# A change to a kernel

A Trainium2 kernel in raw Bass. Each change is traced through the code before it is run; then its result is given, and at the end why.

## The inputs

The reference program's inputs, by name, type and shape:

~~~text
x: float32 [4096, 128]
adj: float32 [4096, 4096]
L0_gnn_kernel: float32 [128, 128]
L0_gnn_bias: float32 [128]
L0_gnn_beta: float32 [4096]
L0_ffn_Wr: float32 [128, 64]
L0_ffn_br: float32 [64]
L0_ffn_W1: float32 [64, 128, 256]
L0_ffn_b1: float32 [64, 256]
L0_ffn_W2: float32 [64, 256, 128]
L0_ffn_b2: float32 [64, 128]
~~~

## The kernel

This version passes the check below. Parts that the changes do not touch are left out, as marked.

~~~python
from contextlib import ExitStack
import numpy as np
import concourse.bass as bass
from concourse import mybir
ALU = mybir.AluOpType
ACT = mybir.ActivationFunctionType
AX_X = mybir.AxisListType.X
F32 = mybir.dt.float32
F32R = mybir.dt.float32r
BF16 = mybir.dt.bfloat16
I32 = mybir.dt.int32
U32 = mybir.dt.uint32
P = 128
N = 4096
D = 128
H = 256
E = 64
K = 2
EPS = 1e-5
HC = H // P
TILES = N // P
GT = 4
NT = 2 * GT
GN = GT * P
GROUPS = N // GN
CJ = 4
CHUNKS = TILES // CJ
ROW = D + 4
ANSWER = D
PAD_DMAS = 8
PAD_RUN = 8
PAD_BLOCKS = P // PAD_RUN // PAD_DMAS
PADS = ((0, 0, 1, 0, 1, 0, 0, 1), (0, 1, 0, 1, 1, 1, 1, 0))
EXPERT_ROWS = N
NO_ANSWER = 1 << 20
SKIP = 1 << 21
B1_COL = H + HC * D
B2_COL = B1_COL + HC
WCOLS = B2_COL + 1
QUAD = 4
SLOTS = 8
SP_SLOTS = 4
BUFS, DEEP = 2, 4
EARLY = 2 * SLOTS
REST_CAP = N * K // P + E
OCTETS = (EARLY + REST_CAP) // SLOTS
SPLIT = 7
FIRST_SPLITS = (5, 6)
PARTS = 3
RING = 5
BATCHES = ((4, 4), (8, 4), (12, 8), (20, 8), (28, 4), (0, 4))
X_BEFORE = (1, 3, 4, 6)
OUT_CH = 4
OUT_STEPS = TILES // OUT_CH
def batch_of(j):
    return next(b for b, (first, count) in enumerate(BATCHES) if first <= j < first + count)
def half_made(b):
    return sum(count // 2 for _, count in BATCHES[:b])
def dve_half(b):
    first, count = BATCHES[b]
    return range(first, first + count // 2)
def act_half(b):
    first, count = BATCHES[b]
    return range(first + count // 2, first + count)
def z_made(j):
    b = batch_of(j)
    if j in dve_half(b):
        return "dve", half_made(b) + j - dve_half(b)[0] + 1
    return "act", half_made(b) + j - act_half(b)[0] + 1
def chunk_order(g):
    return [k for k in range(CHUNKS) if k != g] + [g]
def chunk_no(g, k):
    return g * CHUNKS + k
def is_split(g, k):
    return k < SPLIT if g > 0 else k in FIRST_SPLITS
def split_no(g, k):
    return len(FIRST_SPLITS) + (g - 1) * SPLIT + k if g > 0 else FIRST_SPLITS.index(k)
def chunk_of_split(m):
    if m < len(FIRST_SPLITS):
        return chunk_no(0, FIRST_SPLITS[m])
    m -= len(FIRST_SPLITS)
    return chunk_no(m // SPLIT + 1, m % SPLIT)
def slot_of(g, k):
    return chunk_no(g, k) % RING
def landed(g, k):
    return 16 * (chunk_no(g, k) // RING + 1)
def all_scattered(g):
    return (g // 2 + 1) * GT * K * 16
def lone_wait(eng, semaphore, value, passed):
    eng.wait_ge(semaphore, value)
    eng.sem_inc(passed, 1)
class Steps:
    def __init__(self, eng, sem):
        self.eng, self.sem, self.n = eng, sem, 0
    def after(self, instruction):
        instruction.then_inc(self.sem, 1)
        self.n += 1
        self.eng.wait_ge(self.sem, self.n)
def program(nc, x, adj_t, gnn_w, gnn_b, beta, wr, br, w_pack, out):
    rows = nc.dram_tensor("dispatched_rows", [E * EXPERT_ROWS, ROW], F32).ap()
    y_tok = nc.dram_tensor("expert_answers", [N * K, D], F32).ap()
    with ExitStack() as ctx:
        def sb(name, shape, dt=F32):
            return ctx.enter_context(nc.sbuf_tensor(name, shape, dt))
        def sem(name):
            return ctx.enter_context(nc.semaphore(name))
        def psum(name, cols):
            return ctx.enter_context(nc.psum_tensor(name, [P, cols], F32))
# ... lines 109 to 117 left out
        wrow_ps = spare_bank
        early_ps = spare_bank
        xt_ps = [rank_bank, spare_bank]
        up_ps = agg_ps
# ... lines 122 to 132 left out
        gnn_b_sb = sb("gnn_b_sb", [P, D])
        wr_sb = sb("wr_sb", [P, E])
        br_sb = sb("br_sb", [P, E])
        beta_sb = sb("beta_sb", [P, TILES])
        ident = sb("ident", [P, P])
        last_row = sb("last_row", [P, P])
        before = sb("before", [P, P], BF16)
        ones_b = sb("ones_b", [P, P], BF16)
        ones_f = sb("ones_f", [P, P])
        iota_e = sb("iota_e", [P, E])
        iota_back = sb("iota_back", [P, 1])
        iota_part = sb("iota_part", [P, 1])
        answer_tab = sb("answer_tab", [P, TILES, K])
        eps_sb = sb("eps_sb", [P, 1])
        pad_rows = sb("pad_rows", [P, PAD_RUN * ROW])
        stats = sb("stats", [P, NT, 6])
        mv = sb("mv", [P, NT, 2])
        stats0 = sb("stats0", [P, 2, NT, 6])
        mv0 = sb("mv0", [P, TILES, 2])
# ... lines 152 to 175 left out
        spare = sb("spare", [P, E])
# ... lines 177 to 182 left out
        own_spare = sb("own_spare", [P, E])
        in_use, expert, first, latest, wanted, taken_row, start_row, again = (
            sb(name, [P, 1])[:] for name in ("in_use", "expert", "first", "latest", "wanted", "taken_row", "start_row", "again"))
# ... lines 186 to 192 left out
        handled = sb("handled", [P, E])
        own_handled = sb("own_handled", [P, E])
        held = sb("held", [P, 1])[:]
        base = sb("base", [P, 1])[:]
# ... lines 197 to 199 left out
        def in_ring(cols, pattern, **sizes):
            nonlocal taken
            taken += cols
            assert taken <= RING * CJ * GN
            return ring[:, taken - cols:taken].rearrange(pattern, **sizes)
        w_sb = in_ring(SLOTS * WCOLS, "p (s c) -> p s c", s=SLOTS)
# ... lines 206 to 248 left out
        rank_done = sem("rank_done")
        diff_ready = sem("diff_ready")
        ex_ready = sem("ex_ready")
        slots_ready = sem("slots_ready")
        scattered = [sem(f"scattered{b}") for b in range(2)]
        early_total_done = sem("early_total_done")
        early_list_ready = sem("early_list_ready")
        early_list_turned = sem("early_list_turned")
        early_table_ready = sem("early_table_ready")
        total_done = sem("total_done")
        list_ready = sem("list_ready")
        list_turned = sem("list_turned")
        table_ready = sem("table_ready")
        skip_ready = sem("skip_ready")
        tile_in = [sem(f"tile_in{s}") for s in range(SLOTS)]
        x_turned = sem("x_turned")
        xt_ready = sem("xt_ready")
        up_done = sem("up_done")
        h_ready = sem("h_ready")
# ... lines 268 to 275 left out
        def quads_in_use(eng):
            return eng.value_load(table[1:2, 0:1], min_val=REST_CAP // 2 // QUAD, max_val=(EARLY + REST_CAP) // QUAD)
        def load_starts(engine, starts, first, tiles):
            return nc.values_load_multi_w_load_instructions(
                starts[0:1, bass.ds(first, tiles)], engines=[engine], min_val=0, max_val=E * EXPERT_ROWS - P)[1]
        def wait_scattered_before_last(eng):
            eng.wait_ge(scattered[GROUPS % 2], all_scattered(GROUPS - 2))
            eng.wait_ge(scattered[(GROUPS - 1) % 2], all_scattered(GROUPS - 3))
        def wait_all_scattered(eng):
            eng.wait_ge(scattered[GROUPS % 2], all_scattered(GROUPS - 2))
            eng.wait_ge(scattered[(GROUPS - 1) % 2], all_scattered(GROUPS - 1))
        def load_weights(eng, start, s):
            eng.dma_start(w_sb[:, s], w_pack[bass.ds(start // EXPERT_ROWS, 1)].rearrange("a p c -> (a p) c")).then_inc(tile_in[s], 16)
        def load_rows(eng, start, s):
            eng.dma_start(xin[:, s], rows[bass.ds(start, P), :]).then_inc(tile_in[s], 16)
        def load_tile(eng, start, s):
            load_weights(eng, start, s)
            load_rows(eng, start, s)
        def ahead(eng, turn, half, quads, steps):
            start, end = half * QUAD, half * QUAD + QUAD
            alike = end - max(distance for distance, _ in steps)
            def run(tiles, with_next):
                for s in tiles:
                    for distance, step in steps:
                        n = s + distance
                        if n < end or with_next:
                            if n < SLOTS:
                                step(turn, n)
                            else:
                                step(turn + 1, n - SLOTS)
            run(range(start, alike), False)
            if quads is None:
                run(range(alike, end), True)
            else:
                with eng.If(turn * 2 + (half + 1) < quads):
                    run(range(alike, end), True)
                with eng.If(turn * 2 + (half + 1) >= quads):
                    run(range(alike, end), False)
        SP, ACTIVATION = mybir.EngineType.SP, mybir.EngineType.Activation
        def group(g):
            return slice(g * GT, g * GT + GT)
        block = ctx.enter_context(nc.Block())
        @block.sync
        def _(sp):
            x_tiles = x.rearrange("(p t) f -> p t f", p=P)
            def load_x(b):
                first, count = BATCHES[b]
                sp.dma_start(x_sb[:, first:first + count], x_tiles[:, first:first + count]).then_inc(x_in[b], 16)
            load_x(0)
            def load_chunk(g, k):
                before_n = chunk_no(g, k) - RING
                if before_n >= 0:
                    before_g, before_k = before_n // CHUNKS, before_n % CHUNKS
                    if is_split(before_g, before_k):
                        sp.wait_ge(lo_ready, split_no(before_g, before_k) + 1)
                    else:
                        sp.wait_ge(chunk_used, before_n + 1)
                s = slot_of(g, k)
                sp.dma_start(adj_sb[:, s], adj_t[g, chunk_order(g)[k]]).then_inc(adj_in[s], 16)
            for k in range(CHUNKS):
                load_chunk(0, k)
# ... lines 337 to 339 left out
                if k == 1:
                    sp.wait_ge(bias_zero, 1)
                    sp.dma_start(gnn_w_sb[:], gnn_w).then_inc(params_in, 16)
                    sp.dma_start(beta_sb[:], beta).then_inc(params_in, 16)
                    sp.dma_start(gnn_b_sb[P - 1:P, :], gnn_b.partition_broadcast(1)).then_inc(params_in, 16)
                    sp.dma_start(wr_sb[:], wr).then_inc(params_in, 16)
                    sp.dma_start(br_sb[:], br.partition_broadcast(P)).then_inc(params_in, 16)
            sp.wait_ge(consts, 1)
            blocks = rows.rearrange("(e s r) c -> e s (r c)", e=E, r=PAD_RUN)
            padded = 0
            for g in range(1, GROUPS):
                for k in range(CHUNKS):
                    load_chunk(g, k)
                    for _ in range(PADS[g - 1][k] if g <= len(PADS) else 0):
                        start = padded // PAD_BLOCKS % 2 * E
                        sp.dma_start(blocks[:, padded:padded + PAD_BLOCKS],
                                     pad_rows[start:start + E, None, :].to_broadcast([E, PAD_BLOCKS, PAD_RUN * ROW])).then_inc(prefilled, 16)
                        padded += PAD_BLOCKS
            assert padded == P // PAD_RUN
            def next_tile(start, turn, s):
                sp.wait_ge(down_done, turn * SLOTS + (s + 1 + DEEP))
                load_tile(sp, start, s)
            sp.wait_ge(early_table_ready, 1)
            starts = load_starts(SP, early_table, 0, SP_SLOTS)
            for s in range(SP_SLOTS):
                load_weights(sp, starts[s], s)
            wait_scattered_before_last(sp)
            for s in range(SP_SLOTS):
                load_rows(sp, starts[s], s)
            starts = load_starts(SP, early_table, SLOTS, SP_SLOTS)
            for s in range(SP_SLOTS):
                next_tile(starts[s], 0, s)
            sp.wait_ge(table_ready, 1)
            quads = quads_in_use(sp)
            wait_all_scattered(sp)
            with sp.Fori(1, OCTETS - 1) as turn:
                with sp.If(turn * 2 + 2 < quads):
                    starts = load_starts(SP, table, turn * SLOTS + (SLOTS - EARLY), SP_SLOTS)
                    for s in range(QUAD):
                        next_tile(starts[s], turn, s)
                    with sp.If(turn * 2 + 3 < quads):
                        for s in range(QUAD, SP_SLOTS):
                            next_tile(starts[s], turn, s)
            for s in range(SLOTS):
                sp.wait_ge(y_out[s], ((quads + (1 if s < QUAD else 0)) // 2) * 16)
            answers = y_tok.rearrange("(p t k) f -> p t k f", p=P, k=K)
            for c in range(OUT_STEPS):
                sp.dma_start(y_in[:, c * OUT_CH:(c + 1) * OUT_CH], answers[:, c * OUT_CH:(c + 1) * OUT_CH]).then_inc(y_back[c], 16)
            for c in range(OUT_STEPS):
                sp.wait_ge(o_ready, c + 1)
                sp.dma_start(out.rearrange("(p t) f -> p t f", p=P)[:, c * OUT_CH:(c + 1) * OUT_CH],
                             x_sb[:, c * OUT_CH:(c + 1) * OUT_CH]).then_inc(stored, 16)
            sp.wait_ge(stored, 16 * OUT_STEPS)
        @block.gpsimd
        def _(pool):
# ... lines 395 to 398 left out
            pool.memset(gnn_b_sb[:], 0.0).then_inc(bias_zero, 1)
            pool.memset(ident[:], 0.0)
            pool.memset(last_row[:], 0.0)
            pool.memset(before[:], 0.0)
            pool.memset(ones_f[:], 1.0)
            pool.memset(seen[:], 0.0)
            own.after(pool.memset(payload[:, :, :, :, ANSWER + 1:ROW], 0.0))
            pool.affine_select(out=ident[:], in_=ident[:], compare_op=ALU.not_equal, fill=1.0, base=0,
                               pattern=[[-1, P]], channel_multiplier=1)
            pool.affine_select(out=last_row[:], in_=last_row[:], compare_op=ALU.not_equal, fill=1.0, base=1 - P,
                               pattern=[[0, P]], channel_multiplier=1)
            pool.affine_select(out=before[:], in_=before[:], compare_op=ALU.is_ge, fill=1.0, base=0,
                               pattern=[[-1, P]], channel_multiplier=1)
            pool.iota(iota_e[:], [[1, E]], base=0, channel_multiplier=0, allow_small_or_imprecise_dtypes=True)
            pool.iota(iota_back[:], [[0, 1]], base=-P, channel_multiplier=1, allow_small_or_imprecise_dtypes=True)
            pool.iota(iota_part[:], [[0, 1]], base=0, channel_multiplier=1, allow_small_or_imprecise_dtypes=True)
            pool.iota(answer_tab[:], [[K, TILES], [1, K]], base=0, channel_multiplier=TILES * K,
                      allow_small_or_imprecise_dtypes=True)
            own.after(pool.memset(pad_rows[:], 0.0))
            pool.memset(pad_rows[:].rearrange("p (r c) -> p r c", r=PAD_RUN)[:, :, ANSWER:ANSWER + 1], float(NO_ANSWER))
            own.after(pool.tensor_copy(gnn_wd[:, D:D + 1], last_row[:, 0:1]))
            pool.sem_inc(consts, 1)
            def low_z(b):
                first, count = BATCHES[b]
                pool.wait_ge(z_hi_ready, b + 1)
                for t in range(first, first + count, GT):
                    quad = slice(t, t + GT)
                    pool.tensor_tensor(z_lo[:, quad, :], z_sb[:, quad, :], z_hi[:, quad, :].bitcast(F32),
                                       ALU.subtract).then_inc(z_lo_ready, 1)
            for b in range(len(BATCHES)):
                low_z(b)
            def dispatch(g):
                b = g % 2
                if g >= 2:
                    pool.wait_ge(scattered[b], all_scattered(g - 2))
                own.after(pool.tensor_copy(payload[:, b, :, :, ANSWER], answer_tab[:, group(g), :]))
                pool.wait_ge(mask_ready, g + 1)
                own.after(pool.tensor_tensor(more[:], mask[:, b, 0:2, :], mask[:, b, 2:4, :], ALU.add))
                own.after(pool.tensor_tensor(more[:, 0, :], more[:, 0, :], more[:, 1, :], ALU.add))
                pool.wait_ge(rank_done, g + 1)
                if g == GROUPS - 1:
                    pool.wait_ge(early_total_done, 1)
                pool.tensor_tensor(seen[:], seen[:], more[:, 0, :], ALU.add).then_inc(seen_ready, 1)
                pool.wait_ge(prefilled, 16 * PAD_DMAS)
                pool.wait_ge(z1_ready, g + 1)
                pool.wait_ge(slots_ready, g + 1)
                for t in range(GT):
                    for k in range(K):
                        pool.indirect_dma_start(rows, bass.IndirectOffsetOnAxis(ap=slot[:, b, t, k:k + 1], axis=0),
                                                payload[:, b, t, k, :], None).then_inc(scattered[b], 16)
            for g in range(GROUPS):
                dispatch(g)
            pool.wait_ge(table_ready, 1)
            quads = quads_in_use(pool)
            with pool.Fori(0, OCTETS) as turn:
                for half in range(2):
                    with pool.If(turn * 2 + half < quads):
                        for s in range(half * QUAD, half * QUAD + QUAD):
                            lone_wait(pool, y_ready, turn * SLOTS + (s + 1 + DEEP), passed)
                            pool.indirect_dma_start(y_tok, bass.IndirectOffsetOnAxis(ap=ans[:, s:s + 1], axis=0),
                                                    y_sb[:, s, :], None, bounds_check=N * K - 1,
                                                    oob_is_err=False).then_inc(y_out[s], 16)
        @block.scalar
        def _(act):
# ... lines 463 to 465 left out
            def root_z(b):
                first, count = BATCHES[b]
                act.wait_ge(var0, b + 1)
                nc.scalar.activation(root0[:, first:first + count], mv0[:, first:first + count, 1], ACT.Sqrt,
                                     bias=eps_sb[:]).then_inc(std0, 1)
            def make_z(b):
                act.wait_ge(shift0, b + 1)
                for t in act_half(b):
                    nc.scalar.activation(z_sb[:, t, 0:D - 1], x_sb[:, t, 0:D - 1], ACT.Identity,
                                         bias=shift0_sb[:, t:t + 1], scale=rstd0[:, t:t + 1]).then_inc(z_by_act, 1)
            def high_z(b):
                first, count = BATCHES[b]
                act.wait_ge(z_by_act, half_made(b + 1))
                act.wait_ge(z_by_dve, half_made(b + 1))
                nc.scalar.copy(z_hi[:, first:first + count, :], z_sb[:, first:first + count, :]).then_inc(z_hi_ready, 1)
            root_z(0)
            for b in range(len(BATCHES)):
# ... lines 483 to 486 left out
            def round_chunk(g, k):
                if g == GROUPS:
                    return
                act.wait_ge(adj_in[slot_of(g, k)], landed(g, k))
                m = split_no(g, k)
                if m >= PARTS:
                    act.wait_ge(chunk_used, chunk_of_split(m - PARTS) + 1)
                nc.scalar.copy(high[:, m % PARTS], adj_sb[:, slot_of(g, k)]).then_inc(hi_ready, 1)
            def copy_agg(g):
                act.wait_ge(chunk_used, (g + 1) * CHUNKS)
                nc.scalar.copy(agg_sb[:], agg_ps[g % 2][:]).then_inc(agg_copied, 1)
            def root(g):
                act.wait_ge(var1, g + 1)
                nc.scalar.activation(std[:, 0:GT], mv[:, 0:GT, 1], ACT.Sqrt, bias=eps_sb[:]).then_inc(std1, 1)
            def normalise(g):
                act.wait_ge(shift_ready, g + 1)
                if g >= 2:
                    act.wait_ge(scattered[g % 2], all_scattered(g - 2))
                for t in range(GT):
                    last = nc.scalar.activation(payload[:, g % 2, t, :, 0:D],
                                                x_sb[:, g * GT + t:g * GT + t + 1, :].to_broadcast([P, K, D]), ACT.Identity,
                                                bias=shift[:, t:t + 1], scale=rstd[:, t:t + 1])
                last.then_inc(z1_ready, 1)
            def copy_z1t(g):
                act.wait_ge(z1_turned, g + 1)
                nc.scalar.copy(z1t[:], turn_ps[:]).then_inc(z1t_ready, 1)
            for k in FIRST_SPLITS:
                round_chunk(0, k)
            for k in range(PARTS):
                round_chunk(1, k)
            for g in range(1, GROUPS):
                copy_agg(g - 1)
                round_chunk(g, 3)
                root(g - 1)
                round_chunk(g, 4)
                normalise(g - 1)
                round_chunk(g, 5)
                copy_z1t(g - 1)
                round_chunk(g, 6)
                for k in range(PARTS):
                    round_chunk(g + 1, k)
            copy_agg(GROUPS - 1)
            root(GROUPS - 1)
            normalise(GROUPS - 1)
            copy_z1t(GROUPS - 1)
            act.wait_ge(early_list_turned, 1)
            nc.scalar.copy(early_table[:], early_ps[0:1, E:E + EARLY]).then_inc(early_table_ready, 1)
            act.wait_ge(early_table_ready, 1)
            starts = load_starts(ACTIVATION, early_table, SP_SLOTS, SLOTS - SP_SLOTS)
            for s in range(SP_SLOTS, SLOTS):
                load_weights(act, starts[s - SP_SLOTS], s)
            wait_scattered_before_last(act)
            for s in range(SP_SLOTS, SLOTS):
                load_rows(act, starts[s - SP_SLOTS], s)
            act.wait_ge(diff_ready, 1)
            nc.scalar.activation(ex[:], diff[:], ACT.Exp).then_inc(ex_ready, 1)
            act.sem_inc(y_ready, DEEP)
            def copy_y(turn, s):
                act.wait_ge(down_done, turn * SLOTS + (s + 1 + DEEP))
                nc.scalar.copy(y_sb[:, s, :], down_ps[s % DEEP][:, 0:D]).then_inc(y_ready, 1)
            starts = load_starts(ACTIVATION, early_table, SLOTS + SP_SLOTS, SLOTS - SP_SLOTS)
            for s in range(SLOTS):
                copy_y(0, s)
                if s >= SP_SLOTS:
                    load_tile(act, starts[s - SP_SLOTS], s)
            act.wait_ge(table_ready, 1)
            quads = quads_in_use(act)
            wait_all_scattered(act)
            def copy_octet(turn):
                for half in range(2):
                    with act.If(turn * 2 + half < quads):
                        for s in range(half * QUAD, half * QUAD + QUAD):
                            copy_y(turn, s)
            with act.Fori(1, OCTETS - 1) as turn:
                with act.If(turn * 2 + 3 < quads):
                    starts = load_starts(ACTIVATION, table, turn * SLOTS + (SLOTS + SP_SLOTS - EARLY), SLOTS - SP_SLOTS)
                    for s in range(SLOTS):
                        copy_y(turn, s)
# ... lines 565 to 576 left out
        def _(dve):
            own = Steps(dve, dve_own)
            v = nc.vector
            def spread_x(b):
                first, count = BATCHES[b]
                dve.wait_ge(x_in[b], 16)
                for t in range(count):
                    last = v.bn_stats(stats0[:, b % 2, t, :], x_sb[:, first + t, :])
                own.after(last)
                for t in range(count):
                    last = v.bn_aggr(mv0[:, first + t, :], stats0[:, b % 2, t, :])
                last.then_inc(var0, 1)
            def make_z(b):
                first, count = BATCHES[b]
                tiles = slice(first, first + count)
                dve.wait_ge(std0, b + 1)
                own.after(v.reciprocal(rstd0[:, tiles], root0[:, tiles]))
                v.scalar_tensor_tensor(out=shift0_sb[:, tiles], in0=mv0[:, tiles, 0], scalar=-1.0, in1=rstd0[:, tiles],
                                       op0=ALU.mult, op1=ALU.mult).then_inc(shift0, 1)
                for t in dve_half(b):
                    v.tensor_scalar(z_sb[:, t, 0:D - 1], x_sb[:, t, 0:D - 1], mv0[:, t, 0:1], rstd0[:, t:t + 1],
                                    ALU.subtract, ALU.mult).then_inc(z_by_dve, 1)
            spread_x(0)
            for b in range(len(BATCHES)):
# ... lines 601 to 603 left out
            def low_part(g, k):
                if g == GROUPS:
                    return
                m = split_no(g, k)
                dve.wait_ge(hi_ready, m + 1)
                v.tensor_tensor(low[:, m % PARTS], adj_sb[:, slot_of(g, k)], high[:, m % PARTS].bitcast(F32),
                                ALU.subtract).then_inc(lo_ready, 1)
            def residual(g):
                dve.wait_ge(gnn_done, g + 1)
# ... lines 613 to 624 left out
            def shifts(g):
                dve.wait_ge(std1, g + 1)
                own.after(v.reciprocal(rstd[:, 0:GT], std[:, 0:GT]))
                v.scalar_tensor_tensor(out=shift[:], in0=mv[:, 0:GT, 0], scalar=-1.0, in1=rstd[:, 0:GT],
                                       op0=ALU.mult, op1=ALU.mult).then_inc(shift_ready, 1)
            def add_diag(g):
                k = CHUNKS - 1
                dve.wait_ge(adj_in[slot_of(g, k)], landed(g, k))
                for t in range(GT):
                    own_rows = adj_sb[:, slot_of(g, k), t, t * P:(t + 1) * P]
                    v.scalar_tensor_tensor(out=own_rows, in0=ident[:], scalar=beta_sb[:, g * GT + t:g * GT + t + 1], in1=own_rows,
                                           op0=ALU.mult, op1=ALU.add).then_inc(diag_added, 1)
            def choose(g):
                dve.wait_ge(logits_done, g + 1)
                own.after(v.tensor_tensor(logits[:], logit_ps, br_sb[:, None, :].to_broadcast([P, GT, E]), ALU.add))
                for t in range(GT):
                    last = v.max(top[:, g * GT + t, :], logits[:, t, :])
                own.after(last)
                for t in range(GT):
                    last = v.max_index(top_i[:, t, :], top[:, g * GT + t, :], logits[:, t, :])
                own.after(last)
                own.after(v.tensor_tensor(hot[:], iota_e[:, None, None, :].to_broadcast([P, GT, K, E]),
                                          top_i[:, :, 0:K].to_broadcast([P, GT, K, E]), ALU.is_equal))
                if g > 1:
                    dve.wait_ge(seen_ready, g - 1)
                v.tensor_tensor(mask[:, g % 2], hot[:, :, 0, :], hot[:, :, 1, :], ALU.add).then_inc(mask_ready, 1)
            def place(g):
                dve.wait_ge(rank_done, g + 1)
                for k in range(K):
                    last = v.tensor_tensor(work[:, :, k, :], hot[:, :, k, :], rank_ps, ALU.mult)
                own.after(last)
                own.after(v.tensor_reduce(rank[:], work[:], AX_X, ALU.add))
                v.scalar_tensor_tensor(out=slot[:, g % 2], in0=top_i[:, :, 0:K], scalar=float(EXPERT_ROWS),
                                       in1=rank[:], op0=ALU.mult, op1=ALU.add).then_inc(slots_ready, 1)
            dve.wait_ge(consts, 1)
            dve.wait_ge(wrow_done, 1)
            own.after(v.tensor_tensor(gnn_wd[:, 0:D], gnn_w_sb[:], wrow_ps[:, 0:D], ALU.subtract))
            v.tensor_tensor(gnn_wd[:, 0:D], gnn_wd[:, 0:D], gnn_b_sb[:], ALU.add).then_inc(wd_ready, 1)
            for k in FIRST_SPLITS:
# ... lines 664 to 667 left out
            for g in range(1, GROUPS):
                residual(g - 1)
                low_part(g, 3)
                shifts(g - 1)
                low_part(g, 4)
                low_part(g, 5)
                low_part(g, 6)
                add_diag(g)
                choose(g - 1)
                low_part(g + 1, 0)
                place(g - 1)
                low_part(g + 1, 1)
                low_part(g + 1, 2)
            residual(GROUPS - 1)
            shifts(GROUPS - 1)
            dve.wait_ge(early_total_done, 1)
            own.after(v.tensor_copy(cnt_i[:], early_ps[:, 0:E]))
            own.after(v.tensor_scalar(tiles_i[:], cnt_i[:], 7, None, ALU.logical_shift_right))
            own.after(v.tensor_copy(tiles_f[:], tiles_i[:]))
            own.after(v.tensor_tensor_scan(upto[:], tiles_f[:], ones_f[:, 0:E], 0.0, ALU.add, ALU.mult))
            own.after(v.tensor_scalar(capped[:], upto[:], float(EARLY), None, ALU.min))
            early_total = capped[:, E - 1:E]
            v.tensor_copy(handled[:, 0:1], capped[:, 0:1])
            v.tensor_tensor(handled[:, 1:E], capped[:, 1:E], capped[:, 0:E - 1], ALU.subtract)
            v.tensor_scalar(skip_tab[:, 0:EARLY], iota_e[:, 0:EARLY], early_total, float(SKIP), ALU.is_ge, ALU.mult)
            v.tensor_scalar(past[:], capped[:], iota_part[:], None, ALU.is_le)
            v.tensor_tensor(in_use, iota_part[:], early_total, ALU.is_lt)
            own.after(v.scalar_tensor_tensor(out=lw[:], in0=capped[:], scalar=iota_part[:], in1=capped[:], op0=ALU.is_le, op1=ALU.mult))
            v.tensor_reduce(expert, past[:], AX_X, ALU.add)
            own.after(v.tensor_reduce(first, lw[:], AX_X, ALU.max))
            own.after(v.tensor_scalar(wanted, iota_part[:], first, float(P), ALU.subtract, ALU.mult))
            own.after(v.scalar_tensor_tensor(out=start_row, in0=expert, scalar=float(EXPERT_ROWS), in1=wanted,
                                             op0=ALU.mult, op1=ALU.add))
            v.tensor_copy(early_lst[:, 1:2], in_use)
            v.tensor_tensor(early_lst[:, 0:1], start_row, in_use, ALU.mult).then_inc(early_list_ready, 1)
            choose(GROUPS - 1)
            place(GROUPS - 1)
            v.tensor_tensor(diff[:], top[:, :, 1], top[:, :, 0], ALU.subtract).then_inc(diff_ready, 1)
            dve.wait_ge(total_done, 1)
            v.tensor_scalar(spare[:], last_ps[:, 0:E], float(-P), 0.0, ALU.add, ALU.max)
            own.after(v.tensor_scalar(cnt_i[:], last_ps[:, 0:E], float(P - 1), None, ALU.add))
            own.after(v.tensor_scalar(tiles_i[:], cnt_i[:], 7, None, ALU.logical_shift_right))
            own.after(v.tensor_copy(tiles_f[:], tiles_i[:]))
            own.after(v.tensor_tensor(tiles_f[:], tiles_f[:], handled[:], ALU.subtract))
            own.after(v.tensor_tensor_scan(upto[:], tiles_f[:], ones_f[:, 0:E], 0.0, ALU.add, ALU.mult))
            total = upto[:, E - 1:E]
            v.tensor_scalar(past[:], upto[:], iota_part[:], None, ALU.is_le)
            v.scalar_tensor_tensor(out=lw[:], in0=upto[:], scalar=iota_part[:], in1=upto[:], op0=ALU.is_le, op1=ALU.mult)
            v.tensor_tensor(in_use, iota_part[:], total, ALU.is_lt)
            own.after(v.tensor_scalar(q_i[:, 0:1], total, float(EARLY + QUAD - 1), None, ALU.add))
            v.tensor_scalar(q_i[:, 1:2], q_i[:, 0:1], 2, None, ALU.logical_shift_right)
            own.after(v.tensor_reduce(expert, past[:], AX_X, ALU.add))
            v.tensor_reduce(first, lw[:], AX_X, ALU.max)
            v.scalar_tensor_tensor(out=own_handled[:], in0=iota_e[:], scalar=expert, in1=handled[:], op0=ALU.is_equal, op1=ALU.mult)
            own.after(v.scalar_tensor_tensor(out=own_spare[:], in0=iota_e[:], scalar=expert, in1=spare[:], op0=ALU.is_equal, op1=ALU.mult))
            v.tensor_reduce(latest, own_spare[:], AX_X, ALU.add)
            own.after(v.tensor_reduce(held, own_handled[:], AX_X, ALU.add))
            own.after(v.tensor_tensor(base, first, held, ALU.subtract))
            own.after(v.tensor_scalar(wanted, iota_part[:], base, float(P), ALU.subtract, ALU.mult))
            own.after(v.tensor_tensor(taken_row, wanted, latest, ALU.min))
            own.after(v.scalar_tensor_tensor(out=start_row, in0=expert, scalar=float(EXPERT_ROWS), in1=taken_row,
                                             op0=ALU.mult, op1=ALU.add))
            v.tensor_tensor(lst[:, 0:1], start_row, in_use, ALU.mult)
            v.tensor_copy(lst[:, 1:2], q_i[:, 1:2])
            own.after(v.tensor_tensor(again, wanted, taken_row, ALU.subtract))
            own.after(v.tensor_scalar(again, again, float(-P), in_use, ALU.add, ALU.mult))
            own.after(v.tensor_scalar(again_diag[:], ident[:], again, None, ALU.mult))
            dve.sem_inc(list_ready, 1)
            dve.wait_ge(list_turned, 1)
            v.tensor_copy(table[:], last_ps[0:2, 0:P]).then_inc(table_ready, 1)
            v.tensor_scalar(skip_tab[:, EARLY:EARLY + P], last_ps[:, P:2 * P], iota_back[:], float(SKIP), ALU.is_gt, ALU.mult).then_inc(skip_ready, 1)
            dve.wait_ge(ex_ready, 1)
            own.after(v.tensor_scalar(den[:], ex[:], 1.0, None, ALU.add))
            own.after(v.reciprocal(den[:], den[:]))
            v.tensor_copy(gates[:, :, 0], den[:])
            own.after(v.tensor_tensor(gates[:, :, 1], ex[:], den[:], ALU.mult))
            dve.sem_inc(gates_done, 1)
            dve.wait_ge(skip_ready, 1)
            dve.sem_inc(xt_ready, BUFS)
            dve.sem_inc(h_ready, BUFS)
            quads = quads_in_use(dve)
            def copy_xt(turn, s):
                dve.wait_ge(x_turned, turn * SLOTS + (s + 1 + BUFS))
                dve.wait_ge(up_done, turn * SLOTS + (s + 1))
                v.tensor_copy(xt_sb[:, s % 2, :], xt_ps[s % 2][:, 0:P]).then_inc(xt_ready, 1)
            def relu(turn, s):
                if not isinstance(turn, int) or turn > 0:
                    dve.wait_ge(y_out[s], turn * 16)
                v.tensor_tensor(ans[:, s:s + 1], xin[:, s, ANSWER:ANSWER + 1],
                                skip_tab[:, bass.ds(turn * SLOTS + s, 1)], ALU.add)
                dve.wait_ge(up_done, turn * SLOTS + (s + 1 + BUFS))
                dve.wait_ge(down_done, turn * SLOTS + (s + 1))
                for c in range(HC):
                    last = v.tensor_scalar(h_sb[:, s % DEEP, c, :], up_ps[s % 2][:, c * P:(c + 1) * P],
                                           w_sb[:, s, B1_COL + c:B1_COL + c + 1], 0.0, ALU.add, ALU.max)
                last.then_inc(h_ready, 1)
            steps = [(1, relu), (3, copy_xt)]
# ... lines 765 to 767 left out
            copy_xt(0, 2)
            for half in range(2):
                ahead(dve, 0, half, None, steps)
            with dve.Fori(1, OCTETS) as turn:
                for half in range(2):
# ... lines 773 to 785 left out
        def _(pe):
            mm = nc.tensor.matmul
            def warm(products, where):
                for _ in range(products):
                    mm(where[:, 0:512], ones_b[:], ones_b[:, None, :].to_broadcast([P, GT, P]), start=True, stop=True)
# ... lines 791 to 793 left out
            def gnn(g):
                if g > 0:
                    pe.wait_ge(var1, g)
                pe.wait_ge(wd_ready, 1)
                pe.wait_ge(agg_copied, g + 1)
                for t in range(GT):
                    last = mm(gnn_ps[:, t // 2, t % 2, :], agg_sb[:, t * P:(t + 1) * P], gnn_wd[:], start=True, stop=True)
                last.then_inc(gnn_done, 1)
            def turn_z1(g):
                pe.wait_ge(z1_ready, g + 1)
                for t in range(GT):
                    last = nc.tensor.transpose(turn_ps[:, t * P:(t + 1) * P], payload[:, g % 2, t, 0, 0:D], ident[:])
                last.then_inc(z1_turned, 1)
            def router(g):
                pe.wait_ge(z1t_ready, g + 1)
                for t in range(GT):
                    last = mm(logit_ps[:, t, :], z1t[:, t * P:(t + 1) * P], wr_sb[:], start=True, stop=True)
                last.then_inc(logits_done, 1)
            def ranks(g):
                pe.wait_ge(mask_ready, g + 1)
                if g > 0:
                    pe.wait_ge(seen_ready, g)
                mm(rank_ps, before[:], mask[:, g % 2], start=True, stop=False)
                mm(rank_ps, ones_b[:], seen[:, None, :].to_broadcast([P, GT, E]), start=False, stop=False)
                for t in range(1, GT):
                    last = mm(rank_ps[:, t:GT, :], ones_b[:], mask[:, g % 2, t - 1:t, :].to_broadcast([P, GT - t, E]),
                              start=False, stop=(t == GT - 1))
                last.then_inc(rank_done, 1)
# ... lines 822 to 843 left out
            def no_step(_, j):
                pass
            def z_here(_, j):
                maker, made = z_made(j)
                pe.wait_ge(z_by_dve if maker == "dve" else z_by_act, made)
            for k in range(CHUNKS):
# ... lines 850 to 854 left out
                if k == CHUNKS // 2:
                    pe.wait_ge(consts, 1)
                    pe.wait_ge(params_in, 16 * 5)
                    mm(wrow_ps[:, 0:D], last_row[:], gnn_w_sb[:], start=True, stop=True).then_inc(wrow_done, 1)
            pe.wait_ge(z_lo_ready, TILES // GT)
            for g in range(1, GROUPS):
                def step(j, _):
                    if j == 2:
                        gnn(g - 1)
                    if j == 16:
                        turn_z1(g - 1)
                    if j == 20:
                        router(g - 1)
                    if j == 28:
                        ranks(g - 1)
                for k in range(CHUNKS):
                    (split_chunk if is_split(g, k) else whole_chunk)(g, k, step)
            pe.wait_ge(seen_ready, GROUPS - 1)
            mm(early_ps[:, 0:E], ones_b[:], seen[:], start=True, stop=True).then_inc(early_total_done, 1)
            gnn(GROUPS - 1)
            turn_z1(GROUPS - 1)
            router(GROUPS - 1)
            pe.wait_ge(early_list_ready, 1)
            nc.tensor.transpose(early_ps[0:2, E:E + P], early_lst[:], ident[:]).then_inc(early_list_turned, 1)
            ranks(GROUPS - 1)
            pe.wait_ge(seen_ready, GROUPS)
            mm(last_ps[:, 0:E], ones_b[:], seen[:], start=True, stop=True).then_inc(total_done, 1)
            warm(13, turn_ps)
            pe.wait_ge(list_ready, 1)
            nc.tensor.transpose(last_ps[0:2, 0:P], lst[:], ident[:])
            mm(last_ps[:, P:2 * P], ones_f[:], again_diag[:], start=True, stop=True).then_inc(list_turned, 1)
            warm(12, turn_ps)
            pe.wait_ge(table_ready, 1)
            pe.wait_ge(skip_ready, 1)
            pe.sem_inc(x_turned, BUFS)
            pe.sem_inc(up_done, BUFS)
            pe.sem_inc(down_done, DEEP)
            quads = quads_in_use(pe)
            def turn_x(turn, s):
                pe.wait_ge(tile_in[s], turn * 32 + 32)
                pe.wait_ge(xt_ready, turn * SLOTS + (s + 1))
                nc.tensor.transpose(xt_ps[s % 2][:, 0:P], xin[:, s, 0:D], ident[:]).then_inc(x_turned, 1)
            def up(turn, s):
                pe.wait_ge(xt_ready, turn * SLOTS + (s + 1 + BUFS))
                pe.wait_ge(h_ready, turn * SLOTS + (s + 1))
                for c in range(HC):
                    last = mm(up_ps[s % 2][:, c * P:(c + 1) * P], w_sb[:, s, c * P:(c + 1) * P], xt_sb[:, s % 2, :],
                              start=True, stop=True)
                last.then_inc(up_done, 1)
            def down(turn, s):
                pe.wait_ge(y_ready, turn * SLOTS + (s + 1))
                y = down_ps[s % DEEP][:, 0:D]
                mm(y, w_sb[:, s, B2_COL:B2_COL + 1].to_broadcast([P, P]), ident[:], start=True, stop=False)
                pe.wait_ge(h_ready, turn * SLOTS + (s + 1 + BUFS))
                for c in range(HC):
                    last = mm(y, h_sb[:, s % DEEP, c, :], w_sb[:, s, H + c * D:H + (c + 1) * D],
                              start=False, stop=(c == HC - 1))
                last.then_inc(down_done, 1)
            turn_x(0, 0)
            turn_x(0, 1)
            up(0, 0)
            turn_x(0, 2)
            up(0, 1)
            with pe.Fori(0, OCTETS) as turn:
                for half in range(2):
                    with pe.If(turn * 2 + half < quads):
                        ahead(pe, turn, half, quads, [(3, turn_x), (0, down), (2, up)])
def kernel(x, adj, L0_gnn_kernel, L0_gnn_bias, L0_gnn_beta, L0_ffn_Wr, L0_ffn_br, L0_ffn_W1, L0_ffn_b1, L0_ffn_W2, L0_ffn_b2):
    import concourse.bacc as bacc
    from concourse.bass_utils import run_bass_kernel_spmd
    a = np.asarray
    adj_t = a(adj).reshape(P, GROUPS, GT, P, CHUNKS, CJ).transpose(1, 4, 3, 5, 2, 0).reshape(GROUPS, CHUNKS, P, CJ, GN)
    w1 = a(L0_ffn_W1)
    w2 = a(L0_ffn_W2).reshape(E, HC, P, D).transpose(0, 2, 1, 3).reshape(E, P, HC * D)
    b1 = a(L0_ffn_b1).reshape(E, HC, P).transpose(0, 2, 1)
    b2 = a(L0_ffn_b2).reshape(E, P, 1)
    arrays = {
        "x": a(x), "adj_t": adj_t, "gnn_w": a(L0_gnn_kernel), "gnn_b": a(L0_gnn_bias),
        "beta": a(L0_gnn_beta).reshape(P, TILES), "wr": a(L0_ffn_Wr), "br": a(L0_ffn_br),
        "w_pack": np.concatenate([w1, w2, b1, b2], axis=2),
    }
    arrays = {name: np.ascontiguousarray(v) for name, v in arrays.items()}
    nc = bacc.Bacc("TRN2", target_bir_lowering=False, num_devices=1)
    args = [nc.dram_tensor(name, v.shape, mybir.dt.from_np(v.dtype), kind="ExternalInput").ap() for name, v in arrays.items()]
    out = nc.dram_tensor("out", [N, D], F32, kind="ExternalOutput").ap()
    program(nc, *args, out)
    result = run_bass_kernel_spmd(nc, [arrays], core_ids=[0])
    return result.results[0]["out"]
~~~

## The check

Each version is built for the chip and then run in the instruction-level simulator with its race detector on. The run must end, and the outputs must be finite and agree with the reference within bounds. A version can fail by a data race, a semaphore race, a deadlock, NaN or inf, wrong values, a read of memory that it has not written, or a refusal by the build. The simulator fills memory that was never written with NaN and refuses most reads of bytes that still belong to an earlier tile.

## Change 1, to the kernel above

~~~diff
--- before.py
+++ after.py
@@ -35,8 +35,7 @@
 NO_ANSWER = 1 << 20
 SKIP = 1 << 21
 B1_COL = H + HC * D
-B2_COL = B1_COL + HC
-WCOLS = B2_COL + 1
+WCOLS = B1_COL + HC
 QUAD = 4
 SLOTS = 8
 SP_SLOTS = 4
@@ -96,7 +95,7 @@
         instruction.then_inc(self.sem, 1)
         self.n += 1
         self.eng.wait_ge(self.sem, self.n)
-def program(nc, x, adj_t, gnn_w, gnn_b, beta, wr, br, w_pack, out):
+def program(nc, x, adj_t, gnn_w, gnn_b, beta, wr, br, w_pack, b2, out):
     rows = nc.dram_tensor("dispatched_rows", [E * EXPERT_ROWS, ROW], F32).ap()
     y_tok = nc.dram_tensor("expert_answers", [N * K, D], F32).ap()
     with ExitStack() as ctx:
@@ -139,7 +138,12 @@
         before = sb("before", [P, P], BF16)
         ones_b = sb("ones_b", [P, P], BF16)
         ones_f = sb("ones_f", [P, P])
-        iota_e = sb("iota_e", [P, E])
+        iota_twice = sb("iota_twice", [P, 2, E])
+        iota_e = iota_twice[:, 0, :]
+        b2_in = sb("b2_in", [P, D])
+        b2_parts = sb("b2_parts", [P, D], F32R)
+        own_expert = sb("own_expert", [P, 2, E])
+        chosen = sb("chosen", [P, EARLY + P], F32R)
         iota_back = sb("iota_back", [P, 1])
         iota_part = sb("iota_part", [P, 1])
         answer_tab = sb("answer_tab", [P, TILES, K])
@@ -255,6 +259,13 @@
         early_list_ready = sem("early_list_ready")
         early_list_turned = sem("early_list_turned")
         early_table_ready = sem("early_table_ready")
+        b2_landed = sem("b2_landed")
+        b2_high_ready = sem("b2_high_ready")
+        b2_ready = sem("b2_ready")
+        early_chosen_turned = sem("early_chosen_turned")
+        chosen_turned = sem("chosen_turned")
+        chosen_ready = sem("chosen_ready")
+        own_expert_ready = sem("own_expert_ready")
         total_done = sem("total_done")
         list_ready = sem("list_ready")
         list_turned = sem("list_turned")
@@ -355,6 +366,9 @@
                         sp.dma_start(blocks[:, padded:padded + PAD_BLOCKS],
                                      pad_rows[start:start + E, None, :].to_broadcast([E, PAD_BLOCKS, PAD_RUN * ROW])).then_inc(prefilled, 16)
                         padded += PAD_BLOCKS
+                if g == 2:
+                    for half in range(2):
+                        sp.dma_start(b2_in[half * E:(half + 1) * E, :], b2).then_inc(b2_landed, 16)
             assert padded == P // PAD_RUN
             def next_tile(start, turn, s):
                 sp.wait_ge(down_done, turn * SLOTS + (s + 1 + DEEP))
@@ -409,7 +423,7 @@
                                pattern=[[0, P]], channel_multiplier=1)
             pool.affine_select(out=before[:], in_=before[:], compare_op=ALU.is_ge, fill=1.0, base=0,
                                pattern=[[-1, P]], channel_multiplier=1)
-            pool.iota(iota_e[:], [[1, E]], base=0, channel_multiplier=0, allow_small_or_imprecise_dtypes=True)
+            pool.iota(iota_twice[:], [[0, 2], [1, E]], base=0, channel_multiplier=0, allow_small_or_imprecise_dtypes=True)
             pool.iota(iota_back[:], [[0, 1]], base=-P, channel_multiplier=1, allow_small_or_imprecise_dtypes=True)
             pool.iota(iota_part[:], [[0, 1]], base=0, channel_multiplier=1, allow_small_or_imprecise_dtypes=True)
             pool.iota(answer_tab[:], [[K, TILES], [1, K]], base=0, channel_multiplier=TILES * K,
@@ -448,6 +462,9 @@
                                                 payload[:, b, t, k, :], None).then_inc(scattered[b], 16)
             for g in range(GROUPS):
                 dispatch(g)
+                if g == 3:
+                    pool.wait_ge(b2_high_ready, 1)
+                    pool.tensor_tensor(b2_parts[E:P, :], b2_in[E:P, :], b2_parts[E:P, :].bitcast(F32), ALU.subtract).then_inc(b2_ready, 1)
             pool.wait_ge(table_ready, 1)
             quads = quads_in_use(pool)
             with pool.Fori(0, OCTETS) as turn:
@@ -523,6 +540,9 @@
                 round_chunk(g, 5)
                 copy_z1t(g - 1)
                 round_chunk(g, 6)
+                if g == 3:
+                    act.wait_ge(b2_landed, 2 * 16)
+                    nc.scalar.copy(b2_parts[:], b2_in[:]).then_inc(b2_high_ready, 1)
                 for k in range(PARTS):
                     round_chunk(g + 1, k)
             copy_agg(GROUPS - 1)
@@ -538,6 +558,8 @@
             wait_scattered_before_last(act)
             for s in range(SP_SLOTS, SLOTS):
                 load_rows(act, starts[s - SP_SLOTS], s)
+            act.wait_ge(early_chosen_turned, 1)
+            nc.scalar.copy(chosen[:, 0:EARLY], early_ps[:, E + P:E + P + EARLY]).then_inc(chosen_ready, 1)
             act.wait_ge(diff_ready, 1)
             nc.scalar.activation(ex[:], diff[:], ACT.Exp).then_inc(ex_ready, 1)
             act.sem_inc(y_ready, DEEP)
@@ -695,6 +717,7 @@
             own.after(v.scalar_tensor_tensor(out=lw[:], in0=capped[:], scalar=iota_part[:], in1=capped[:], op0=ALU.is_le, op1=ALU.mult))
             v.tensor_reduce(expert, past[:], AX_X, ALU.add)
             own.after(v.tensor_reduce(first, lw[:], AX_X, ALU.max))
+            v.tensor_scalar(own_expert[:], iota_twice[:], expert, None, ALU.is_equal)
             own.after(v.tensor_scalar(wanted, iota_part[:], first, float(P), ALU.subtract, ALU.mult))
             own.after(v.scalar_tensor_tensor(out=start_row, in0=expert, scalar=float(EXPERT_ROWS), in1=wanted,
                                              op0=ALU.mult, op1=ALU.add))
@@ -718,8 +741,8 @@
             v.tensor_scalar(q_i[:, 1:2], q_i[:, 0:1], 2, None, ALU.logical_shift_right)
             own.after(v.tensor_reduce(expert, past[:], AX_X, ALU.add))
             v.tensor_reduce(first, lw[:], AX_X, ALU.max)
-            v.scalar_tensor_tensor(out=own_handled[:], in0=iota_e[:], scalar=expert, in1=handled[:], op0=ALU.is_equal, op1=ALU.mult)
-            own.after(v.scalar_tensor_tensor(out=own_spare[:], in0=iota_e[:], scalar=expert, in1=spare[:], op0=ALU.is_equal, op1=ALU.mult))
+            v.scalar_tensor_tensor(out=own_handled[:], in0=iota_e, scalar=expert, in1=handled[:], op0=ALU.is_equal, op1=ALU.mult)
+            own.after(v.scalar_tensor_tensor(out=own_spare[:], in0=iota_e, scalar=expert, in1=spare[:], op0=ALU.is_equal, op1=ALU.mult))
             v.tensor_reduce(latest, own_spare[:], AX_X, ALU.add)
             own.after(v.tensor_reduce(held, own_handled[:], AX_X, ALU.add))
             own.after(v.tensor_tensor(base, first, held, ALU.subtract))
@@ -733,6 +756,8 @@
             own.after(v.tensor_scalar(again, again, float(-P), in_use, ALU.add, ALU.mult))
             own.after(v.tensor_scalar(again_diag[:], ident[:], again, None, ALU.mult))
             dve.sem_inc(list_ready, 1)
+            dve.wait_ge(early_chosen_turned, 1)
+            v.tensor_scalar(own_expert[:], iota_twice[:], expert, None, ALU.is_equal).then_inc(own_expert_ready, 1)
             dve.wait_ge(list_turned, 1)
             v.tensor_copy(table[:], last_ps[0:2, 0:P]).then_inc(table_ready, 1)
             v.tensor_scalar(skip_tab[:, EARLY:EARLY + P], last_ps[:, P:2 * P], iota_back[:], float(SKIP), ALU.is_gt, ALU.mult).then_inc(skip_ready, 1)
@@ -742,6 +767,9 @@
             v.tensor_copy(gates[:, :, 0], den[:])
             own.after(v.tensor_tensor(gates[:, :, 1], ex[:], den[:], ALU.mult))
             dve.sem_inc(gates_done, 1)
+            dve.wait_ge(chosen_turned, 1)
+            v.tensor_copy(chosen[:, EARLY:EARLY + P], early_ps[:, 2 * P:3 * P]).then_inc(chosen_ready, 1)
+            dve.wait_ge(chosen_ready, 2)
             dve.wait_ge(skip_ready, 1)
             dve.sem_inc(xt_ready, BUFS)
             dve.sem_inc(h_ready, BUFS)
@@ -876,6 +904,8 @@
             router(GROUPS - 1)
             pe.wait_ge(early_list_ready, 1)
             nc.tensor.transpose(early_ps[0:2, E:E + P], early_lst[:], ident[:]).then_inc(early_list_turned, 1)
+            pe.wait_ge(early_table_ready, 1)
+            nc.tensor.transpose(early_ps[:, E + P:E + 2 * P], own_expert[:], ident[:]).then_inc(early_chosen_turned, 1)
             ranks(GROUPS - 1)
             pe.wait_ge(seen_ready, GROUPS)
             mm(last_ps[:, 0:E], ones_b[:], seen[:], start=True, stop=True).then_inc(total_done, 1)
@@ -883,7 +913,12 @@
             pe.wait_ge(list_ready, 1)
             nc.tensor.transpose(last_ps[0:2, 0:P], lst[:], ident[:])
             mm(last_ps[:, P:2 * P], ones_f[:], again_diag[:], start=True, stop=True).then_inc(list_turned, 1)
+            pe.wait_ge(chosen_ready, 1)
+            pe.wait_ge(own_expert_ready, 1)
+            nc.tensor.transpose(early_ps[:, 2 * P:3 * P], own_expert[:], ident[:]).then_inc(chosen_turned, 1)
             warm(12, turn_ps)
+            pe.wait_ge(b2_ready, 1)
+            pe.wait_ge(chosen_ready, 2)
             pe.wait_ge(table_ready, 1)
             pe.wait_ge(skip_ready, 1)
             pe.sem_inc(x_turned, BUFS)
@@ -904,7 +939,7 @@
             def down(turn, s):
                 pe.wait_ge(y_ready, turn * SLOTS + (s + 1))
                 y = down_ps[s % DEEP][:, 0:D]
-                mm(y, w_sb[:, s, B2_COL:B2_COL + 1].to_broadcast([P, P]), ident[:], start=True, stop=False)
+                mm(y, chosen[:, bass.ds(turn * SLOTS + s, 1)].to_broadcast([P, P]), b2_parts[:], start=True, stop=False)
                 pe.wait_ge(h_ready, turn * SLOTS + (s + 1 + BUFS))
                 for c in range(HC):
                     last = mm(y, h_sb[:, s % DEEP, c, :], w_sb[:, s, H + c * D:H + (c + 1) * D],
@@ -927,11 +962,10 @@
     w1 = a(L0_ffn_W1)
     w2 = a(L0_ffn_W2).reshape(E, HC, P, D).transpose(0, 2, 1, 3).reshape(E, P, HC * D)
     b1 = a(L0_ffn_b1).reshape(E, HC, P).transpose(0, 2, 1)
-    b2 = a(L0_ffn_b2).reshape(E, P, 1)
     arrays = {
         "x": a(x), "adj_t": adj_t, "gnn_w": a(L0_gnn_kernel), "gnn_b": a(L0_gnn_bias),
         "beta": a(L0_gnn_beta).reshape(P, TILES), "wr": a(L0_ffn_Wr), "br": a(L0_ffn_br),
-        "w_pack": np.concatenate([w1, w2, b1, b2], axis=2),
+        "w_pack": np.concatenate([w1, w2, b1], axis=2), "b2": a(L0_ffn_b2),
     }
     arrays = {name: np.ascontiguousarray(v) for name, v in arrays.items()}
     nc = bacc.Bacc("TRN2", target_bir_lowering=False, num_devices=1)
~~~

### Trace

1. Hunks, in order.
- `WCOLS = B1_COL + HC`: 512+2 = 514 columns instead of 515. `B2_COL` is gone.
- `program` gains `b2`.
- SBUF: `iota_twice` [P,2,E] with `iota_e` as its view, `b2_in` [P,128], `b2_parts` [P,128] F32R, `own_expert` [P,2,E], `chosen` [P,144] F32R.
- Seven new semaphores.
- SP: two DMAs into `b2_in` after g == 2.
- Pool: iota over two copies. After `dispatch(3)`, it subtracts into `b2_parts[E:P]`.
- ACT: rounding copy into `b2_parts` at g == 3. Later it copies `early_ps[:, 192:208]` into `chosen[:, 0:16]`.
- DVE: `own_expert` is written twice, and `early_ps[:, 256:384]` is copied to `chosen[:, 16:144]`.
- PE: transposes into `early_ps` columns 192:320 and 256:384, extra waits, and a new bias product in `down`.
- Host: `w_pack` loses b2, and b2 is passed alone.

2. Argument order and widths. The dictionary ends with `"w_pack"`, `"b2"`, and the signature has `w_pack, b2, out`. The host array has 256+256+2 = 514 columns, equal to `WCOLS`. The printed code has no further use of `B2_COL`. `in_ring(SLOTS * WCOLS, ...)` takes 4112 columns instead of 4120, so ring tensors allocated after it move 8 columns down. Early weight loads wait for `early_table_ready`. That follows the PE's `early_list_turned`, issued after the last adjacency product in the PE's ordered stream, so the shift brings no new overlap with adjacency data.

3. b2 load. `b2_in[half * E:(half + 1) * E, :]` covers partitions 0:64 and 64:128, both with all 64 experts. Each DMA adds 16 to `b2_landed`. ACT waits for 32, the full sum of both, so no partial count can satisfy it. Could SP be held from this point by ACT's wait at g == 3? SP's last load in g == 2 is chunk 23. It needs chunk 18, which is (2,2), and waits for its `lo_ready`. `low_part(2, 2)` is at the end of DVE's g = 1 pass, fed by ACT's `round_chunk(2, 2)` in its own g = 1 pass. Both precede ACT's g = 3 wait.

4. High and low parts. ACT writes all 128 partitions of `b2_parts` and raises `b2_high_ready`. Pool waits for it after `dispatch(3)`. That dispatch needs `z1_ready >= 4`, given by `normalise(3)` in ACT's g = 4 pass, after the copy, so the wait cannot hang. Pool then writes `b2_in - high` to partitions 64:128 in place, element for element at the same addresses. All operands are in SBUF, which Pool may reach. Partitions 0:64 hold the high part and 64:128 the remainder. PE waits for `b2_ready`, which follows ACT's write through Pool's wait.

5. `own_expert`, first use. `expert` is written, then `own.after` of `first` waits. DVE is strict FIFO, and that later instruction's increment also covers the earlier reduce. The compare writes 128 values per partition: the one-hot repeated twice. `early_list_ready` is raised by a later DVE instruction, and PE waits for it before its two transposes. Read and write are ordered.

6. Early transpose in the spare bank. The bank holds 512 fp32 columns. Columns 192:320 fit. Is any reader still in this bank? DVE's read of `early_ps[:, 0:E]` ends before `early_list_ready`. ACT's read of row 0 at 64:80 ends before `early_table_ready`, and PE now does `pe.wait_ge(early_table_ready, 1)`. The Trainium skill's PSUM page makes a same-bank access by two engines an error even at other columns. That wait is exactly what separates them.

7. From `early_chosen_turned` to ACT's read of 192:208, does PE write the bank again? PE runs `ranks(7)` and the total, warm products and list products. `xt_ps[0]` is `rank_bank`, and the rank product is presumably there. The home of `last_ps` is in left-out lines. In the passing version, PE wrote `last_ps` with no wait for ACT's early-table read, so sharing the spare bank would already have been unordered; this supports a separate bank without showing it. The next printed spare-bank write is preceded by `pe.wait_ge(chosen_ready, 1)`.

8. Late path. DVE waits for `early_chosen_turned` before overwriting `own_expert`, which closes write-after-read against PE. `expert` then holds the late value and is not written again. PE waits for `own_expert_ready`, writes columns 256:384 and raises `chosen_turned`. DVE copies them. PE waits for `chosen_ready >= 2` before `turn_x(0, 1)` writes `xt_ps[1]`, the same bank. That closes the last bank overlap.

9. `chosen_ready` is raised by both ACT and DVE. Can DVE's increment meet PE's wait for 1? DVE's increment follows `chosen_turned`, which PE raises after its own wait for 1. Only ACT can give the first. Waits for 2 need both, so there is no ambiguity.

10. Cycle search. PE waits for `early_table_ready`. ACT needs `early_list_turned`, issued by PE just before. ACT then needs groups 5 and 6 scattered: Pool's dispatches 5 and 6 need only earlier ranks. PE's wait for `chosen_ready >= 1` therefore ends. DVE raises `list_ready` before waiting for `early_chosen_turned`, and raises `own_expert_ready` before `list_turned`. It reaches `chosen_turned` after `ex_ready`, which ACT gives after `diff_ready`, raised long before. SP needs nothing new here. Every wait has an earlier, reachable source.

11. Indices. REST_CAP = 64+64 = 128 and OCTETS = 144/8 = 18. `turn * SLOTS + s` is 0 at first, 75 at turn 9 slot 3, and 143 last. `chosen` has 144 columns. Columns 0:16 match early partitions 0:16. Column 16+m matches late entry m, as `table` uses `- EARLY`. The product sums partition e (high) and 64+e (low), giving b2[e] for all token rows. For unused tiles `expert` is 64 and no iota value matches, so the column is zero and finite, and those answers are skipped.

12. Operand forms. The bias product has both operands F32R, both written through F32R outputs. The stationary broadcast of one column was already used. New forms are a register offset on the stationary operand and a [P,2,E] contiguous input to `transpose`. The skill's operand description (start address plus steps and counts) can encode both. What the builder accepts for them is not shown. The later fp32 products accumulate into the same fp32 bank with `start=False`, and no start flag intervenes in that group. `iota_e` is now an access pattern indexed with `None` in `choose`, a further builder question.

13. Space. New SBUF is 512 (`b2_in`) + 512 (`b2_parts`) + 512 (`own_expert`) + 576 (`chosen`) + 256 (extra iota) = 2368 bytes per partition. The total cannot be formed from the printed lines.

14. Weighing. No fault was found. The riskiest new access is PE's reuse of the spare bank at columns 256:384 and then by `turn_x`. It is closed by `pe.wait_ge(chosen_ready, 1)` and `pe.wait_ge(chosen_ready, 2)`. The remaining doubt is builder refusal of a new operand form or of space. The forecast is a pass.

Verdict before the run: it passes the check (chance of passing: 80 in 100).

### Result

The version was refused by the build.

~~~text
AssertionError: a register-held lhsT / LDWEIGHTS address is not supported with float32r operands
  line 956, in _: ahead(pe, turn, half, quads, [(3, turn_x), (0, down), (2, up)])
  line 317, in ahead: run(range(start, alike), False)
  line 314, in run: step(turn, n)
  line 942, in down: mm(y, chosen[:, bass.ds(turn * SLOTS + s, 1)].to_broadcast([P, P]), b2_parts[:], start=True, stop=False)
~~~

## Trying a fix

The message refuses a register-held lhsT address with float32r operands. Its line 942 is the new bias product in `down`: `turn` comes from `pe.Fori`, so `chosen[:, bass.ds(turn * SLOTS + s, 1)]` has a register-held offset, and `chosen` and `b2_parts` are F32R. The replaced product took its stationary column at the Python index `s`. No other printed product has a register-held operand. With float32r operands a repair must give PE a fixed address. Swapping operands would transpose the answers. DVE's `relu` already picks a `skip_tab` column by the same index, so it can copy the column of `chosen` into slot `s` of a small F32R tensor. PE must then wait for `h_ready` before the bias product. `chosen` can be plain F32, with 8 columns more because `relu`, one tile ahead, forms index 144 at turn 17.

~~~diff
--- before.py
+++ after.py
@@ -144,5 +144,6 @@
         b2_parts = sb("b2_parts", [P, D], F32R)
         own_expert = sb("own_expert", [P, 2, E])
-        chosen = sb("chosen", [P, EARLY + P], F32R)
+        chosen = sb("chosen", [P, EARLY + P + SLOTS])
+        picked = sb("picked", [P, SLOTS], F32R)
         iota_back = sb("iota_back", [P, 1])
         iota_part = sb("iota_part", [P, 1])
@@ -786,4 +787,5 @@
                 dve.wait_ge(up_done, turn * SLOTS + (s + 1 + BUFS))
                 dve.wait_ge(down_done, turn * SLOTS + (s + 1))
+                v.tensor_copy(picked[:, s:s + 1], chosen[:, bass.ds(turn * SLOTS + s, 1)])
                 for c in range(HC):
                     last = v.tensor_scalar(h_sb[:, s % DEEP, c, :], up_ps[s % 2][:, c * P:(c + 1) * P],
@@ -940,6 +942,6 @@
                 pe.wait_ge(y_ready, turn * SLOTS + (s + 1))
                 y = down_ps[s % DEEP][:, 0:D]
-                mm(y, chosen[:, bass.ds(turn * SLOTS + s, 1)].to_broadcast([P, P]), b2_parts[:], start=True, stop=False)
                 pe.wait_ge(h_ready, turn * SLOTS + (s + 1 + BUFS))
+                mm(y, picked[:, s:s + 1].to_broadcast([P, P]), b2_parts[:], start=True, stop=False)
                 for c in range(HC):
                     last = mm(y, h_sb[:, s % DEEP, c, :], w_sb[:, s, H + c * D:H + (c + 1) * D],
~~~

Every PE operand of the bias product now has a fixed address. The copy precedes the increment of `h_ready` in DVE's order. Before it overwrites slot `s`, the `down_done` wait shows that the tile 4 back is finished, and the slot was last read 8 back. No wait is added, so no cycle arises. The risks are 64 more bytes per partition, a refusal of the step-0 F32R column, and a fault that the refused build hid. A pass is likely. Chance of passing: 80 in 100.

The patched version failed with a data race.

~~~text
RaceCondition: Serialization hazard (Pool instruction with Q7 core 4 reading SBUF partitions 64-79 then Pool instruction with Q7 core 0 reading SBUF partitions 64-79): the earlier instruction is Pool instruction #73 and engine Pool is only synchronized with Pool instructions through #72 when the current instruction issues; two Q7 cores both reading, or both writing, the same 16 SBUF partitions at the same time can corrupt data and hang the Pool engine (seen on trn2 hardware). Make the Pool engine wait for the earlier instruction's completion before it issues the current one.
Earlier instruction:
I-720 :  PL TensorTensor wait:S[rank_done]>=4 out=[dt.bfloat16@seen_set:[[64, 128], [1, 64]]] in=[dt.bfloat16@seen_set:[[64, 128], [1, 64]], dt.bfloat16@more_set:[[128, 128], [1, 64]]] op=AluOpType.add  update:S[seen_ready]++1
Current instruction:
[cut]
~~~

### A second try, on top of the first

The first fault is gone: the build now accepts the bias product, and the run shows a fault that the refusal hid. The named earlier instruction is Pool's add into `seen` in `dispatch(3)`, the one that waits for `rank_done` at 4. Core 4 serves its partitions 64-79. The text of the current instruction is cut, but the change's subtraction over `b2_parts[E:P, :]` starts at partition 64, so core 0 serves 64-79 there. It follows that dispatch, and no Pool wait covers the add. The copy into `payload` in `dispatch(4)` would meet the subtraction likewise. A repair could fence it on both sides on Pool. Moving it to DVE, where `low_part` has the same operand types, removes both meetings. Placed after `low_part(4, 2)`, it follows ACT's rounding copy. No other printed Pool compute instruction starts past partition 0.

~~~diff
--- before.py
+++ after.py
@@ -464,7 +464,4 @@
             for g in range(GROUPS):
                 dispatch(g)
-                if g == 3:
-                    pool.wait_ge(b2_high_ready, 1)
-                    pool.tensor_tensor(b2_parts[E:P, :], b2_in[E:P, :], b2_parts[E:P, :].bitcast(F32), ALU.subtract).then_inc(b2_ready, 1)
             pool.wait_ge(table_ready, 1)
             quads = quads_in_use(pool)
@@ -702,4 +699,7 @@
                 low_part(g + 1, 1)
                 low_part(g + 1, 2)
+                if g == 3:
+                    dve.wait_ge(b2_high_ready, 1)
+                    v.tensor_tensor(b2_parts[E:P, :], b2_in[E:P, :], b2_parts[E:P, :].bitcast(F32), ALU.subtract).then_inc(b2_ready, 1)
             residual(GROUPS - 1)
             shifts(GROUPS - 1)
~~~

Pool no longer runs a compute instruction from partition 64. `low_part(4, 2)` already waits for ACT's `round_chunk(4, 2)`, issued after the copy that raises `b2_high_ready`, so the new DVE wait adds no cycle. Both inputs start at partition 64, in one quadrant, and PE still waits for `b2_ready`. What remains is a hidden fault in the spare bank or the expert loop, which the stopped run had not reached. Chance of passing: 84 in 100.

The patched version passed the check.

The run confirms that the build accepts the fixed-address bias product and that the race over partitions 64-79 is gone; the patched version was not run on a chip. The patch cures both faults. The text of the race's current instruction is cut; that the race went when the subtraction left Pool bears out that it was the subtraction. The patch gives up the bias product's place ahead of the wait for `h_ready`, and moves the subtraction from Pool to DVE. Keeping it on Pool, fenced on both sides, would be another repair, which was not run. Index 144 rests on the left-out DVE loop lines, so the eight extra columns are not proven needed.

## Why change 1 failed

The rule that decides the refusal comes from the build: a float32r product cannot take its stationary operand at a register-held address. The product before the change used a Python index, and its moving operand `ident` was plain F32.

The second rule is about Pool. The Q7 cores are counted from an operand's start partition, 16 partitions to a core. The Trainium skill's GPSIMD page adds that consecutive Pool instructions are no barrier between cores: each core begins its next share as soon as it has finished the last. Two instructions with different start partitions can therefore put two cores on the same 16 partitions at once, unless Pool waits for the earlier one's completion in between. Before the change every printed Pool compute instruction started at partition 0, so each core kept its own partitions.

On a chip. The build refuses this version, so no program exists and nothing reaches a chip.

The trace in hindsight. Step 12 named the new form, "a register offset on the stationary operand", noted that both operands are F32R, and let it go because the skill's operand description can encode it. Being encodable does not show that this matmul form is accepted for this dtype. "The stationary broadcast of one column was already used" held only for `w_sb` with a fixed `s`, against `ident` in plain F32. The printed code showed the contrast: products inside the `Fori` indexed their operands by `s` or `c`, while `turn` served in waits, conditions, `load_starts` and DVE's `skip_tab` read. The refusal rule itself is not printed before the run; the novelty was.

Step 4 missed the second fault. It checked addresses, SBUF reach and the order against ACT and PE, but not Pool against Pool. An operand that starts at partition 64 called for a count of cores.

Step 14 ranked the spare bank as the riskiest access and left the builder as a remaining doubt. The new operand and the new start partition should have led.

To carry over. When a change makes a matmul's stationary operand depend on a loop register, check the dtype together with the address: by this build's message, a float32r pair needs a fixed lhsT address. When it gives Pool an operand with a new start partition, recount which Q7 core serves which partitions. Where two cores can meet on the same 16 partitions, make Pool wait for the earlier instruction's completion before it issues the later one, or move the work to another engine.
